# A change to a kernel

A Trainium2 kernel in Tile for eight cores. Each change is traced through the code before it is run; then its result is given, and at the end why.

## The reference

~~~python
import numpy as np
import jax
import jax.numpy as jnp
def _softmax(x, axis=-1):
    return jax.nn.softmax(x, axis=axis)
def _gelu(x):
    return jax.nn.gelu(x, approximate=True)
def _silu(x):
    return jax.nn.silu(x)
def _sigmoid(x):
    return jax.nn.sigmoid(x)
def _layernorm(x, axis=-1, eps=1e-05):
    m = jnp.mean(x, axis=axis, keepdims=True)
    v = jnp.var(x, axis=axis, keepdims=True)
    return (x - m) / jnp.sqrt(v + eps)
def _scatter_add(tgt, idx, src, axis=0):
    return tgt.at[idx].add(src)
def _segment_sum(src, seg, n):
    return jax.ops.segment_sum(src, seg, n)
kernel_name = 'mk_sandwich_d1_jaxref_r4_6669b2'
def setup_float32(seed: int=0):
    np.random.seed(seed)
    _w = jnp.asarray
    def _L0_attn_setup():
        import math
        import jax, jax.numpy as jnp
        import numpy as np
        B, S, D, H, DH = (2, 512, 256, 16, 64)
        INNER = H * DH
        def _l2norm(t):
            n = jnp.linalg.norm(t, axis=-1, keepdims=True)
            return t / jnp.maximum(n, 1e-12)
        key = jax.random.key(0)
        k0, k1, k2, k3 = jax.random.split(key, 4)
        x = jax.random.normal(k0, (B, S, D), dtype=jnp.float32)
        w_q = jax.random.normal(k1, (D, INNER), dtype=jnp.float32) * 0.02
        w_kv = jax.random.normal(k2, (D, 2 * INNER), dtype=jnp.float32) * 0.02
        w_out = jax.random.normal(k3, (INNER, D), dtype=jnp.float32) * 0.02
        b_out = jnp.zeros((D,), dtype=jnp.float32)
        scale_init = -math.log(math.log2(S ** 2 - S))
        scale = jnp.full((1, H, 1, 1), scale_init, dtype=jnp.float32)
        return {'x': x, 'w_q': w_q, 'w_kv': w_kv, 'w_out': w_out, 'b_out': b_out, 'scale': scale}
    _L0_attn_in = _L0_attn_setup()
    def _L0_ffn_setup():
        import jax, jax.numpy as jnp
        import numpy as np
        D_IN, D_HID = (256, 1024)
        def _ternary(key, shape):
            return jax.random.randint(key, shape, -1, 2).astype(jnp.float32)
        def _tlin(x, w, s):
            return jnp.einsum('bsi,oi->bso', x, w) * s
        key = jax.random.key(0)
        ks = jax.random.split(key, 12)
        inv = lambda fan: 1.0 / np.sqrt(fan).astype(np.float32)
        return {'x': jax.random.normal(ks[0], (4, 512, D_IN), dtype=jnp.float32), 'w1_w': _ternary(ks[1], (D_HID, D_IN)), 'w1_s': jax.random.uniform(ks[2], (D_HID,), dtype=jnp.float32) * inv(D_IN), 'w2_w': _ternary(ks[3], (D_HID, D_IN)), 'w2_s': jax.random.uniform(ks[4], (D_HID,), dtype=jnp.float32) * inv(D_IN), 'h1_w': _ternary(ks[5], (D_HID, D_HID)), 'h1_s': jax.random.uniform(ks[6], (D_HID,), dtype=jnp.float32) * inv(D_HID), 'h2_w': _ternary(ks[7], (D_HID, D_HID)), 'h2_s': jax.random.uniform(ks[8], (D_HID,), dtype=jnp.float32) * inv(D_HID), 'w3_w': _ternary(ks[9], (D_IN, D_HID)), 'w3_s': jax.random.uniform(ks[10], (D_IN,), dtype=jnp.float32) * inv(D_HID)}
    _L0_ffn_in = _L0_ffn_setup()
    _d = {'L0_attn_x': _L0_attn_in['x'], 'L0_attn_w_q': _L0_attn_in['w_q'], 'L0_attn_w_kv': _L0_attn_in['w_kv'], 'L0_attn_w_out': _L0_attn_in['w_out'], 'L0_attn_b_out': _L0_attn_in['b_out'], 'L0_attn_scale': _L0_attn_in['scale'], 'L0_ffn_w1_w': _L0_ffn_in['w1_w'], 'L0_ffn_w1_s': _L0_ffn_in['w1_s'], 'L0_ffn_w2_w': _L0_ffn_in['w2_w'], 'L0_ffn_w2_s': _L0_ffn_in['w2_s'], 'L0_ffn_h1_w': _L0_ffn_in['h1_w'], 'L0_ffn_h1_s': _L0_ffn_in['h1_s'], 'L0_ffn_h2_w': _L0_ffn_in['h2_w'], 'L0_ffn_h2_s': _L0_ffn_in['h2_s'], 'L0_ffn_w3_w': _L0_ffn_in['w3_w'], 'L0_ffn_w3_s': _L0_ffn_in['w3_s']}
    _x0 = _d['L0_attn_x']
    _d['L0_attn_x'] = jax.random.normal(jax.random.fold_in(jax.random.key(0), 1), (8, 512, 256), dtype=_x0.dtype)
    del _x0
    return _d
def reference_float32(L0_attn_x, L0_attn_w_q, L0_attn_w_kv, L0_attn_w_out, L0_attn_b_out, L0_attn_scale, L0_ffn_w1_w, L0_ffn_w1_s, L0_ffn_w2_w, L0_ffn_w2_s, L0_ffn_h1_w, L0_ffn_h1_s, L0_ffn_h2_w, L0_ffn_h2_s, L0_ffn_w3_w, L0_ffn_w3_s):
    def _L0_attn_ref(x, w_q, w_kv, w_out, b_out, scale):
        import math
        import jax, jax.numpy as jnp
        import numpy as np
        B, S, D, H, DH = (2, 512, 256, 16, 64)
        INNER = H * DH
        def _l2norm(t):
            n = jnp.linalg.norm(t, axis=-1, keepdims=True)
            return t / jnp.maximum(n, 1e-12)
        b, s, _ = x.shape
        h = scale.shape[1]
        q = (x @ w_q).reshape(b, s, h, -1).transpose(0, 2, 1, 3)
        kv = x @ w_kv
        k, v = jnp.split(kv, 2, axis=-1)
        k = k.reshape(b, s, h, -1).transpose(0, 2, 1, 3)
        v = v.reshape(b, s, h, -1).transpose(0, 2, 1, 3)
        q = _l2norm(q) * jnp.exp(scale)
        k = _l2norm(k)
        sim = jnp.einsum('bhid,bhjd->bhij', q, k)
        attn = jax.nn.softmax(sim, axis=-1)
        out = jnp.einsum('bhij,bhjd->bhid', attn, v)
        out = out.transpose(0, 2, 1, 3).reshape(b, s, h * out.shape[-1])
        return out @ w_out + b_out
    def _L0_ffn_ref(x, w1_w, w1_s, w2_w, w2_s, h1_w, h1_s, h2_w, h2_s, w3_w, w3_s):
        import jax, jax.numpy as jnp
        import numpy as np
        D_IN, D_HID = (256, 1024)
        def _ternary(key, shape):
            return jax.random.randint(key, shape, -1, 2).astype(jnp.float32)
        def _tlin(x, w, s):
            return jnp.einsum('bsi,oi->bso', x, w) * s
        h = jax.nn.silu(_tlin(x, w1_w, w1_s)) * _tlin(x, w2_w, w2_s)
        h = jax.nn.gelu(_tlin(h, h1_w, h1_s), approximate=False)
        h = jax.nn.gelu(_tlin(h, h2_w, h2_s), approximate=False)
        return _tlin(h, w3_w, w3_s)
    x = L0_attn_x
    x = x + _layernorm(_L0_attn_ref(_layernorm(x, axis=-1), L0_attn_w_q, L0_attn_w_kv, L0_attn_w_out, L0_attn_b_out, L0_attn_scale), axis=-1)
    x = x + _layernorm(_L0_ffn_ref(_layernorm(x, axis=-1), L0_ffn_w1_w, L0_ffn_w1_s, L0_ffn_w2_w, L0_ffn_w2_s, L0_ffn_h1_w, L0_ffn_h1_s, L0_ffn_h2_w, L0_ffn_h2_s, L0_ffn_w3_w, L0_ffn_w3_s), axis=-1)
    return x
_drawn_inputs = setup_float32
def setup_float32(seed=0):
    import zlib
    import numpy as np
    out = dict(_drawn_inputs(seed))
    spreads = {'L0_attn_b_out': (0.0, 0.1), 'L0_attn_scale': (-2.8902151584625244, 0.2)}
    factors = {}
    for name, (base, spread) in spreads.items():
        noise = np.random.default_rng([zlib.crc32(name.encode()), seed]).standard_normal(out[name].shape)
        drawn = base * np.exp(spread * noise) if base else spread * noise
        out[name] = jnp.asarray(drawn.astype(out[name].dtype))
    for name, factor in factors.items():
        out[name] = (out[name] * factor).astype(out[name].dtype)
    return out
def setup_inputs():
    return {k: jnp.asarray(v).astype(jnp.bfloat16) for k, v in setup_float32(0).items()}
def reference(**inputs):
    out = reference_float32(**{k: v.astype(jnp.float32) for k, v in inputs.items()})
    return jax.tree.map(lambda v: v.astype(jnp.bfloat16), out)
~~~

## The kernel

This version passes the check below.

~~~python
import concourse.bass as bass
from concourse import mybir
from concourse.masks import make_identity
AF = mybir.ActivationFunctionType
ALU = mybir.AluOpType
BF = mybir.dt.bfloat16
F32 = mybir.dt.float32
SHARD = ("core_a", "core_b", "hbm")
ALL = [list(range(8))]
PSUM = bass.MemoryType.PSUM
ENG = mybir.EngineType
def input_shard_spec():
    return {
        "L0_attn_x": (SHARD, None, None),
        "L0_ffn_w1_w": (SHARD, None),
        "L0_ffn_w2_w": (SHARD, None),
        "L0_ffn_h1_w": (SHARD, None),
        "L0_ffn_h2_w": (SHARD, None),
        "L0_ffn_w3_w": (None, SHARD),
    }
def kernel(tc, ins, outs):
    nc = tc.nc
    I = {k.replace("L0_", ""): v[tuple(slice(None) for _ in v.shape)] for k, v in ins.items()}
    out = outs[0]
    from contextlib import ExitStack
    with ExitStack() as ctx:
        cst = ctx.enter_context(tc.tile_pool(name="cst", bufs=1))
        x_sb = cst.tile([128, 4, 256], BF, name="x_sb")
        x_d = I["attn_x"][0].rearrange("(t p) d -> p t d", p=128)
        nc.sync.dma_start(out=x_sb[:, 0:2, :], in_=x_d[:, 0:2, :])
        nc.scalar.dma_start(out=x_sb[:, 2:4, :], in_=x_d[:, 2:4, :])
        wq = cst.tile([128, 2, 1024], BF, name="wq")
        wk = cst.tile([128, 2, 1024], BF, name="wk")
        wv = cst.tile([128, 2, 1024], BF, name="wv")
        wq_d = I["attn_w_q"].rearrange("(k p) n -> p k n", p=128)
        wkv_d = I["attn_w_kv"].rearrange("(k p) n -> p k n", p=128)
        nc.sync.dma_start(out=wq[:, :, 0:512], in_=wq_d[:, :, 0:512])
        nc.scalar.dma_start(out=wk[:, :, 0:512], in_=wkv_d[:, :, 0:512])
        nc.sync.dma_start(out=wv[:, :, 0:512], in_=wkv_d[:, :, 1024:1536])
        nc.sync.dma_start(out=wq[:, :, 512:1024], in_=wq_d[:, :, 512:1024])
        nc.sync.dma_start(out=wk[:, :, 512:1024], in_=wkv_d[:, :, 512:1024])
        nc.sync.dma_start(out=wv[:, :, 512:1024], in_=wkv_d[:, :, 1536:2048])
        raw12 = cst.tile([128, 512], BF, name="raw12")
        rawh1 = cst.tile([128, 1024], BF, name="rawh1")
        rawh2 = cst.tile([128, 1024], BF, name="rawh2")
        raw3 = cst.tile([128, 2, 128], BF, name="raw3")
        nc.sync.dma_start(out=raw12[:, 0:256], in_=I["ffn_w1_w"])
        nc.sync.dma_start(out=raw12[:, 256:512], in_=I["ffn_w2_w"])
        nc.sync.dma_start(out=rawh1[:], in_=I["ffn_h1_w"])
        nc.sync.dma_start(out=rawh2[:], in_=I["ffn_h2_w"])
        nc.sync.dma_start(out=raw3[:], in_=I["ffn_w3_w"].rearrange("(a p) i -> p a i", p=128))
        wo = cst.tile([128, 8, 256], BF, name="wo")
        nc.sync.dma_start(out=wo[:], in_=I["attn_w_out"].rearrange("(k p) n -> p k n", p=128))
        ident = cst.tile([128, 128], BF, name="ident")
        make_identity(nc, ident[:])
        scl = cst.tile([128, 16], BF, name="scl")
        nc.gpsimd.dma_start(out=scl[:], in_=I["attn_scale"].rearrange("a h b c -> (a b c) h").to_broadcast([128, 16]))
        srow = cst.tile([34, 128], BF, name="srow")
        for n, nm in enumerate(("w1_s", "w2_s", "h1_s", "h2_s")):
            nc.sync.dma_start(out=srow[n * 8:n * 8 + 8, :], in_=I["ffn_" + nm].rearrange("(a p) -> a p", p=128))
        nc.sync.dma_start(out=srow[32:34, :], in_=I["ffn_w3_s"].rearrange("(a p) -> a p", p=128))
        bo = cst.tile([128, 256], BF, name="bo")
        nc.gpsimd.memset(bo[:], 0.0)
        nc.sync.dma_start(out=bo[0:1, :], in_=I["attn_b_out"].rearrange("(a n) -> a n", a=1))
        warm = cst.tile([128, 512], BF, name="warm")
        nc.vector.memset(warm[:], 0.0)
        ones1 = cst.tile([128, 128], BF, name="ones1")
        nc.vector.memset(ones1[:], 1.0)
        sel2 = cst.tile([128, 2], BF, name="sel2")
        nc.vector.memset(sel2[:], 0.0)
        nc.vector.memset(sel2[0:64, 0:1], 1.0)
        nc.vector.memset(sel2[64:128, 1:2], 1.0)
        nhalf = cst.tile([128, 4], F32, name="nhalf")
        nc.vector.memset(nhalf[:], -0.5)
        rbs = [cst.tile([128, 4, 128], BF, name=f"rb{i}") for i in range(2)]
        for t in rbs:
            nc.gpsimd.memset(t[:], 0.0)
        V = cst.tile([128, 4, 16, 65], BF, name="V")
        nc.gpsimd.memset(V[:, :, :, 64:65], 1.0)
        selT = cst.tile([128, 4, 128], BF, name="selT")
        G1 = cst.tile([128, 8, 512], BF, name="G1")
        G2 = cst.tile([128, 8, 1024], BF, name="G2")
        G3 = cst.tile([128, 8, 1280], BF, name="G3")
        loc1 = cst.tile([128, 512], BF, name="loc1")
        loc2 = cst.tile([128, 1024], BF, name="loc2")
        loc3 = cst.tile([128, 1280], BF, name="loc3")
        ev = [cst.tile([128, 8, 256], BF, name=f"ev{t}") for t in range(4)]
        ev.append(cst.tile([64, 8, 256], BF, name="ev4"))
        scol = cst.tile([128, 34], F32, name="scol")
        hs1 = cst.tile([128, 8], F32, name="hs1")
        s12 = cst.tile([128, 8], F32, name="s12")
        qk = ctx.enter_context(tc.tile_pool(name="qk", bufs=1))
        wrk = ctx.enter_context(tc.tile_pool(name="wrk", bufs=2))
        sml = ctx.enter_context(tc.tile_pool(name="sml", bufs=4))
        ps = ctx.enter_context(tc.tile_pool(name="ps", bufs=2, space=PSUM))
        evd = nc.dram_tensor("evd", [128, 8, 1024], BF)
        cc = ctx.enter_context(tc.collective(replica_groups=ALL, shared_outs=[G1[:], G2[:], G3[:]] + [e[:] for e in ev] + [evd[:]], sems=9))
        ctx.enter_context(tc.manual_schedule(engines={ENG.PE, ENG.Activation, ENG.DVE, ENG.Pool}))
        nc.scalar.preload_act_table_set("natural_log_exp_and_others")
        def pj(shape, dt, name):
            return ps.tile(shape, dt, name=name, tag="pj", bufs=3)
        def allgather(i, dst, src):
            cc.remote_dma_broadcast_einops(dst[:], src, remote_sem=cc.sems[i], repeat="R p f -> S p R f")
            cc.wait_inc(cc.sems[i], 16, acquire=[dst[:]])
        OT = qk.tile([128, 8, 512], BF, name="OT")
        qh = qk.tile([128, 8, 512], BF, name="qh")
        kh = qk.tile([128, 8, 512], BF, name="kh")
        wps = ps.tile([128, 512], F32, name="wps", tag="O", bufs=1)
        def warmup(n):
            for _ in range(n):
                nc.tensor.matmul(wps[:], lhsT=ones1[:], rhs=warm[:], start=True, stop=True)
        warmup(7)
        xnT = cst.tile([128, 2, 512], BF, name="xnT")
        raws, sqs, rTs, pts = {}, {}, {}, {}
        def Amm(g, i, tag="pj", lo=0, n=512):
            pp, a = i // 2, i % 2
            w = wk if a else wq
            p = 2 * g + pp
            if (a, p) not in pts:
                pts[a, p] = ps.tile([128, 512], F32, name="pt", tag=tag, bufs=3 if tag == "pj" else 2)
            pt = pts[a, p]
            for k in range(2):
                nc.tensor.matmul(pt[:, lo:lo + n], lhsT=w[:, k, p * 128:(p + 1) * 128], rhs=xnT[:, k, lo:lo + n], start=(k == 0), stop=(k == 1))
        def Aev(g, i):
            pp, a = i // 2, i % 2
            p = 2 * g + pp
            pt = pts.pop((a, p))
            raw = wrk.tile([128, 512], BF, name="raw", bufs=8)
            if g >= 1 and i == 3:
                nc.vector.tensor_copy(out=raw[:], in_=pt[:])
            else:
                nc.scalar.copy(raw[:], pt[:])
            raws[a, p] = raw
            sq = wrk.tile([128, 512], BF, name="sq", bufs=5)
            eng = nc.gpsimd if g >= 1 and i in (0, 1) else nc.vector
            eng.tensor_tensor(out=sq[:], in0=raw[:], in1=raw[:], op=ALU.mult)
            sqs[a, p] = sq
        def A(g, i, tag="pj"):
            Amm(g, i, tag)
            Aev(g, i)
        mv = cst.tile([128, 4, 2], F32, name="mv")
        xn = cst.tile([128, 4, 256], BF, name="xn")
        for c in range(2):
            sts = [sml.tile([128, 6], F32, name="st") for _ in range(2)]
            for t in range(2):
                nc.vector.bn_stats(out=sts[t][:], in_=x_sb[:, 2 * c + t, :])
            for t in range(2):
                nc.vector.bn_aggr(out=mv[:, 2 * c + t, :], in_=sts[t][:])
            for t in (2 * c, 2 * c + 1):
                nc.vector.tensor_scalar(out=xn[:, t, :], in0=x_sb[:, t, :], scalar1=mv[:, t, 0:1], scalar2=None, op0=ALU.subtract)
            tp = pj([128, 2, 256], BF, "tpx")
            for t in range(2):
                for k in range(2):
                    nc.tensor.transpose(tp[:, k, t * 128:(t + 1) * 128], xn[:, 2 * c + t, k * 128:(k + 1) * 128], ident[:])
            nc.scalar.copy(xnT[:, :, c * 256:(c + 1) * 256], tp[:])
            if c == 0:
                Amm(0, 0, "S", 0, 256)
                Amm(0, 1, "S", 0, 256)
        var = cst.tile([128, 4, 1], F32, name="var")
        nc.vector.tensor_scalar(out=var[:], in0=mv[:, :, 1:2], scalar1=1e-5, scalar2=None, op0=ALU.add)
        irs2 = cst.tile([128, 4, 1], F32, name="irs2")
        nc.vector.reciprocal(out=irs2[:], in_=var[:])
        rs = cst.tile([128, 4, 1], F32, name="rs")
        nc.scalar.activation(rs[:], var[:], AF.Ln)
        nc.scalar.activation(rs[:], rs[:], AF.Exp, scale=-0.5)
        rsk = cst.tile([128, 4, 1], F32, name="rsk")
        nc.vector.tensor_scalar(out=rsk[:], in0=rs[:], scalar1=1024.0, scalar2=None, op0=ALU.mult)
        for b in range(4):
            nc.vector.tensor_copy(out=selT[:, b, :].rearrange("p (h d) -> p h d", d=64), in_=ident[:, 2 * b:2 * b + 2].unsqueeze(2).to_broadcast([128, 2, 64]))
        esc = cst.tile([128, 16], F32, name="esc")
        rse = cst.tile([128, 4, 16], F32, name="rse")
        def Bss(g):
            ss = pj([128, 4, 8], F32, "ss")
            for pp in range(2):
                for a in range(2):
                    c = a * 4 + pp * 2
                    for t in range(4):
                        nc.tensor.matmul(ss[:, t, c:c + 2], lhsT=sqs[a, 2 * g + pp][:, t * 128:(t + 1) * 128], rhs=sel2[:], start=True, stop=True)
            sm = sml.tile([128, 4, 8], F32, name="sm")
            nc.vector.tensor_tensor(out=sm[:], in0=ss[:], in1=irs2[:].to_broadcast([128, 4, 8]), op=ALU.mult)
            nc.vector.tensor_scalar(out=sm[:], in0=sm[:], scalar1=1e-24, scalar2=None, op0=ALU.max)
            sms[g] = sm
        sms = {}
        def Brs(g):
            sm = sms.pop(g)
            nc.scalar.activation(sm[:], sm[:], AF.Ln, scale=float(2 ** 20))
            r = sml.tile([128, 4, 8], F32, name="r")
            nc.scalar.activation(r[:], sm[:], AF.Exp, scale=-0.5)
            rb = rbs[g % 2]
            nc.vector.tensor_tensor(out=rb[:, :, 0:4], in0=r[:, :, 0:4], in1=rse[:, :, g * 4:(g + 1) * 4], op=ALU.mult)
            nc.vector.tensor_tensor(out=rb[:, :, 4:8], in0=r[:, :, 4:8], in1=rsk[:].to_broadcast([128, 4, 4]), op=ALU.mult)
        def Btr(g):
            rb = rbs[g % 2]
            tr = pj([128, 512], BF, "tr")
            for t in range(4):
                nc.tensor.transpose(tr[:, t * 128:(t + 1) * 128], rb[:, t, :], ident[:])
            rT = wrk.tile([128, 512], BF, name="rT", bufs=2)
            nc.vector.tensor_copy(out=rT[:], in_=tr[:])
            rTs[g] = rT
        def C(g, pp):
            for a, dst in ((0, qh), (1, kh)):
                p = 2 * g + pp
                bc = pj([128, 512], F32, "bc")
                nc.tensor.matmul(bc[:], lhsT=selT[:, a * 2 + pp, :], rhs=rTs[g][:], start=True, stop=True)
                nc.vector.tensor_tensor(out=dst[:, p, :], in0=bc[:], in1=raws[a, p][:], op=ALU.mult)
        vts = {}
        def vmm(hh, t, tag="pj"):
            pt = ps.tile([128, 512], F32, name="pt", tag=tag, bufs=3 if tag == "pj" else 2)
            for k in range(2):
                nc.tensor.matmul(pt[:], lhsT=xnT[:, k, t * 128:(t + 1) * 128], rhs=wv[:, k, hh * 512:(hh + 1) * 512], start=(k == 0), stop=(k == 1))
            vts[hh, t] = pt
        def vev(hh, t):
            dst = V[:, t, hh * 8:(hh + 1) * 8, 0:64]
            src = vts.pop((hh, t))[:].rearrange("p (h d) -> p h d", d=64)
            if hh == 1 or t == 2:
                nc.vector.tensor_scalar(out=dst, in0=src, scalar1=rs[:, t, :], scalar2=None, op0=ALU.mult)
            else:
                nc.scalar.mul(dst, src, rs[:, t, :])
        def vproj(hh, t):
            vmm(hh, t)
            vev(hh, t)
        UN = [(0, 0), (0, 1), (1, 0), (0, 2), (0, 3), (1, 1), (0, 4), (0, 5), (1, 2), (0, 6), (0, 7), (1, 3), (1, 4), (1, 5), (1, 6), (1, 7)]
        PTs, osbs = {}, {}
        def S(n, jj):
            c, p = UN[n]
            if jj == 0:
                PTs[n] = wrk.tile([128, 2, 2, 2, 256], BF, name="PT", bufs=3)
            s = ps.tile([128, 2, 2, 256], F32, name="S", tag="S", bufs=2)
            for j in range(2):
                for hh in range(2):
                    sl = slice(hh * 64, hh * 64 + 64)
                    jt = jj * 2 + j
                    nc.tensor.matmul(s[:, hh, j, :], lhsT=kh[sl, p, jt * 128:(jt + 1) * 128], rhs=qh[sl, p, c * 256:(c + 1) * 256], start=True, stop=True)
            nc.scalar.activation(PTs[n][:, jj], s[:], AF.Exp, scale=30.0)
        def AV(n, tag="O"):
            c, p = UN[n]
            PT = PTs.pop(n)
            osb = wrk.tile([128, 2, 128], BF, name="osb")
            O = ps.tile([128, 2, 2, 65], F32, name="O", tag=tag, bufs=1 if tag == "O" else 3)
            for hh in range(2):
                for t in range(2):
                    for j in range(4):
                        nc.tensor.matmul(O[:, hh, t, :], lhsT=PT[:, j // 2, hh, j % 2, t * 128:(t + 1) * 128], rhs=V[:, j, 2 * p + hh, :], start=(j == 0), stop=(j == 3))
            ri = sml.tile([128, 2, 2, 1], F32, name="ri")
            nc.vector.reciprocal(out=ri[:], in_=O[:, :, :, 64:65])
            nc.vector.tensor_tensor(out=osb[:].rearrange("p t (h d) -> p h t d", d=64), in0=O[:, :, :, 0:64], in1=ri[:].to_broadcast([128, 2, 2, 64]), op=ALU.mult)
            osbs[n] = osb
        def TO(n):
            c, p = UN[n]
            osb = osbs.pop(n)
            tp = pj([128, 256], BF, "tpo")
            for t in range(2):
                nc.tensor.transpose(tp[:, t * 128:(t + 1) * 128], osb[:, t, :], ident[:])
            nc.vector.tensor_copy(out=OT[:, p, c * 256:(c + 1) * 256], in_=tp[:])
        def tblocks(dst, blocks):
            tw = pj([128, 1024], BF, "tw")
            n = len(blocks)
            for b, src in enumerate(blocks):
                nc.tensor.transpose(tw[:, b * 128:(b + 1) * 128], src, ident[:])
            nc.vector.tensor_copy(out=dst, in_=tw[:, 0:n * 128])
        def scales():
            ts = pj([128, 34], BF, "ts")
            nc.tensor.transpose(ts[:], srow[:], ident[0:34, 0:34])
            nc.vector.tensor_copy(out=scol[:], in_=ts[:])
            nc.vector.tensor_scalar(out=hs1[:], in0=scol[:, 0:8], scalar1=0.5, scalar2=None, op0=ALU.mult)
            nc.vector.tensor_tensor(out=s12[:], in0=hs1[:], in1=scol[:, 8:16], op=ALU.mult)
            for a in range(2):
                nc.vector.tensor_scalar(out=raw3[:, a, :], in0=raw3[:, a, :], scalar1=scol[:, 32 + a:33 + a], scalar2=None, op0=ALU.mult)
        def W(i):
            if i == 0:
                tblocks(loc1[:], [raw12[:, b * 128:(b + 1) * 128] for b in range(4)])
                allgather(0, G1, loc1[:])
            elif i == 1 or i == 2:
                o = (i - 1) * 512
                tblocks(loc2[:, o:o + 512], [rawh1[:, o + b * 128:o + (b + 1) * 128] for b in range(4)])
                if i == 2:
                    allgather(1, G2, loc2[:])
            elif i == 3:
                tblocks(loc3[:, 0:512], [rawh2[:, b * 128:(b + 1) * 128] for b in range(4)])
            elif i == 4:
                tblocks(loc3[:, 512:1024], [rawh2[:, b * 128:(b + 1) * 128] for b in range(4, 8)])
                tblocks(loc3[:, 1024:1280], [raw3[:, a, :] for a in range(2)])
                allgather(2, G3, loc3[:])
        x2 = cst.tile([128, 4, 256], F32, name="x2")
        xb = cst.tile([128, 4, 256], F32, name="xb")
        xn2T = cst.tile([128, 2, 512], BF, name="xn2T")
        def stats2(srcs, n=2):
            m = sml.tile([128, n, 2], F32, name=f"m{n}")
            sts = [sml.tile([128, 6], F32, name="st") for _ in range(n)]
            for i in range(n):
                nc.vector.bn_stats(out=sts[i][:], in_=srcs[i])
            for i in range(n):
                nc.vector.bn_aggr(out=m[:, i, :], in_=sts[i][:])
            r = sml.tile([128, n, 1], F32, name=f"rst{n}")
            nc.vector.tensor_scalar(out=r[:], in0=m[:, :, 1:2], scalar1=1e-5, scalar2=None, op0=ALU.add)
            nc.gpsimd.tensor_tensor(out=r[:], in0=r[:], in1=nhalf[:, 0:n].unsqueeze(2), op=ALU.pow)
            return m, r
        ys, L = {}, {}
        def OP(c, t):
            if t == 0:
                ys[c] = pj([128, 2, 256], F32, "y")
            y = ys[c]
            for p in range(8):
                nc.tensor.matmul(y[:, t, :], lhsT=OT[:, p, c * 256 + t * 128:c * 256 + (t + 1) * 128], rhs=wo[:, p, :], start=(p == 0), stop=False)
            nc.tensor.matmul(y[:, t, :], lhsT=ones1[:], rhs=bo[:], start=False, stop=True)
        def LN(c, step):
            y = ys[c]
            T = 2 * c
            if step == 0:
                L[c] = stats2([y[:, 0, :], y[:, 1, :]])
            elif step == 1:
                m, r = L[c]
                for t in range(2):
                    nc.vector.scalar_tensor_tensor(out=x2[:, T + t, :], in0=y[:, t, :], scalar=r[:, t, :], in1=x_sb[:, T + t, :], op0=ALU.mult, op1=ALU.add)
                mr = sml.tile([128, 2, 1], F32, name="mr")
                nc.vector.tensor_tensor(out=mr[:], in0=m[:, :, 0:1], in1=r[:], op=ALU.mult)
                m2, r2 = stats2([x2[:, T, :], x2[:, T + 1, :]])
                L[c] = (mr, m2, r2)
            elif step == 2:
                mr, m2, r2 = L[c]
                nb = sml.tile([128, 2, 1], F32, name="nb")
                nc.vector.scalar_tensor_tensor(out=nb[:], in0=m2[:, :, 0:1], scalar=-1.0, in1=r2[:], op0=ALU.mult, op1=ALU.mult)
                xn2 = wrk.tile([128, 2, 256], BF, name="xn2")
                if c == 1:
                    nc.scalar.activation(xn2[:, 0, :], x2[:, T, :], AF.Identity, scale=r2[:, 0, :], bias=nb[:, 0, :])
                for t in range(c, 2):
                    nc.vector.tensor_scalar(out=xn2[:, t, :], in0=x2[:, T + t, :], scalar1=r2[:, t, :], scalar2=nb[:, t, :], op0=ALU.mult, op1=ALU.add)
                for t in range(2):
                    nc.gpsimd.tensor_tensor(out=xb[:, T + t, :], in0=x2[:, T + t, :], in1=mr[:, t, :].to_broadcast([128, 256]), op=ALU.subtract)
                L[c] = xn2
            else:
                xn2 = L[c]
                tp = pj([128, 2, 256], BF, "tp2")
                for t in range(2):
                    for k in range(2):
                        nc.tensor.transpose(tp[:, k, t * 128:(t + 1) * 128], xn2[:, t, k * 128:(k + 1) * 128], ident[:])
                nc.scalar.copy(xn2T[:, :, c * 256:(c + 1) * 256], tp[:])
        h = [[[cst.tile([128, 256], BF, name=f"h{l}_{c}_{m}") for m in range(8)] for c in range(2)] for l in range(2)]
        h.append(h[0])
        def w12(c, m):
            cs = slice(c * 256, (c + 1) * 256)
            if m % 2 == 0:
                z = ps.tile([128, 2, 256], F32, name="zz", tag="S", bufs=2)
            else:
                z = pj([128, 2, 256], F32, "zz")
            z1, z2 = z[:, 0, :], z[:, 1, :]
            for k in range(2):
                nc.tensor.matmul(z1, lhsT=G1[:, m, k * 128:(k + 1) * 128], rhs=xn2T[:, k, cs], start=(k == 0), stop=(k == 1))
            for k in range(2):
                nc.tensor.matmul(z2, lhsT=G1[:, m, 256 + k * 128:256 + (k + 1) * 128], rhs=xn2T[:, k, cs], start=(k == 0), stop=(k == 1))
            th = wrk.tile([128, 256], F32, name="th", bufs=3)
            nc.scalar.activation(th[:], z1, AF.Tanh, scale=hs1[:, m:m + 1])
            if m % 2 == 0:
                u = wrk.tile([128, 256], F32, name="u", bufs=3)
                nc.vector.scalar_tensor_tensor(out=u[:], in0=th[:], scalar=1.0, in1=z1, op0=ALU.add, op1=ALU.mult)
                nc.vector.scalar_tensor_tensor(out=h[0][c][m][:], in0=z2, scalar=s12[:, m:m + 1], in1=u[:], op0=ALU.mult, op1=ALU.mult)
            else:
                z2s = wrk.tile([128, 256], BF, name="z2s", bufs=2)
                nc.scalar.mul(z2s[:], z2, s12[:, m:m + 1])
                ub = wrk.tile([128, 256], BF, name="ub", bufs=2)
                nc.vector.scalar_tensor_tensor(out=ub[:], in0=th[:], scalar=1.0, in1=z1, op0=ALU.add, op1=ALU.mult)
                nc.vector.tensor_tensor(out=h[0][c][m][:], in0=z2s[:], in1=ub[:], op=ALU.mult)
        def hid(l, c, ms, lo=0, n=256):
            G = G2 if l == 1 else G3
            ms = list(ms)
            zs = {}
            def mm(m, ks):
                if m not in zs:
                    zs[m] = pj([128, n], F32, "z")
                for k in ks:
                    nc.tensor.matmul(zs[m][:], lhsT=G[:, m, k * 128:(k + 1) * 128], rhs=h[l - 1][c][k][:, lo:lo + n], start=(k == 0), stop=(k == 7))
            for m in ms:
                if m == 0 and len(ms) > 1:
                    mm(0, range(7))
                    mm(1, range(7))
                    mm(0, [7])
                elif m == 1 and 0 in ms:
                    mm(1, [7])
                else:
                    mm(m, range(8))
                col = 8 + l * 8 + m
                nc.scalar.activation(h[l][c][m][:, lo:lo + n], zs[m][:], AF.Gelu, scale=scol[:, col:col + 1])
        fin = cst.tile([128, 4, 256], BF, name="fin")
        yy = {}
        TILES = [(0, 128), (128, 128), (256, 128), (384, 64), (448, 64)]
        def w3(i):
            lo, n = TILES[i]
            t, o = lo // 128, lo % 128
            yy[i] = ps.tile([128, 256], F32, name="y3", tag="S", bufs=2)
            for k in range(8):
                nc.tensor.matmul(yy[i][o:o + n, :], lhsT=h[2][t // 2][k][:, lo % 256:lo % 256 + n], rhs=G3[:, k, 1024:1280], start=(k == 0), stop=(k == 7))
        def fin_ln(i):
            lo, n = TILES[i]
            t, o = lo // 128, lo % 128
            P = slice(o, o + n)
            y = yy[i][P, :]
            st = sml.tile([128, 6], F32, name="st")
            nc.vector.bn_stats(out=st[P], in_=y)
            m = sml.tile([128, 2], F32, name="m1")
            nc.vector.bn_aggr(out=m[P], in_=st[P])
            r = sml.tile([128, 1], F32, name="rst1")
            nc.vector.tensor_scalar(out=r[P], in0=m[P, 1:2], scalar1=1e-5, scalar2=None, op0=ALU.add)
            nc.gpsimd.tensor_tensor(out=r[P], in0=r[P], in1=nhalf[P, 0:1], op=ALU.pow)
            tmp = wrk.tile([128, 256], F32, name="tmp")
            nc.vector.tensor_scalar(out=tmp[P], in0=y, scalar1=m[P, 0:1], scalar2=None, op0=ALU.subtract)
            nc.vector.scalar_tensor_tensor(out=fin[P, t, :], in0=tmp[P], scalar=r[P], in1=xb[P, t, :], op0=ALU.mult, op1=ALU.add)
        def send(i):
            lo, n = TILES[i]
            t, o = lo // 128, lo % 128
            P = slice(o, o + n)
            e = ev[i][0:n]
            cc.remote_dma_broadcast_einops(e, fin[P, t, :], remote_sem=cc.sems[3 + i], repeat="R p f -> S p R f")
            cc.wait_inc(cc.sems[3 + i], 16, acquire=[e])
            nc.sync.dma_start(out=out[:, lo:lo + n, :].rearrange("r p d -> p r d"), in_=e)
        flag = cst.tile([1, 1], mybir.dt.int32, name="flag")
        regs = {}
        def unsafe_flag():
            mx = sml.tile([1, 1], F32, name="mx")
            nc.vector.tensor_reduce(out=mx[:], in_=scl[0:1, :], axis=mybir.AxisListType.X, op=ALU.max)
            nc.vector.tensor_scalar(out=flag[:], in0=mx[:], scalar1=-100.0, scalar2=None, op0=ALU.is_gt)
        def load_flag():
            regs["unsafe"] = nc.values_load(flag[0:1, 0:1], min_val=0, max_val=1)
        def max_attention():
            with tc.For_i(0, 8, 1) as i:
                p = bass.ds(i, 1)
                osf = wrk.tile([128, 4, 128], BF, name="osf", tag="raw", bufs=8)
                qc = wrk.tile([128, 512], BF, name="qc", tag="raw", bufs=8)
                nc.vector.tensor_copy(out=qc[:], in_=qh[:, p, :].rearrange("d o i -> d (o i)"))
                kc = wrk.tile([128, 512], BF, name="kc", tag="raw", bufs=8)
                nc.vector.tensor_copy(out=kc[:], in_=kh[:, p, :].rearrange("d o i -> d (o i)"))
                vc = wrk.tile([128, 4, 2, 65], BF, name="vc", bufs=1)
                nc.vector.tensor_copy(out=vc[:], in_=V[:, :, bass.ds(2 * i, 2), :])
                for hh in range(2):
                    sl = slice(hh * 64, hh * 64 + 64)
                    for it in range(4):
                        isl = slice(it * 128, (it + 1) * 128)
                        s = ps.tile([128, 512], F32, name="Sf", tag="S", bufs=2)
                        nc.tensor.matmul(s[:], lhsT=qc[sl, isl], rhs=kc[sl, :], start=True, stop=True)
                        nm = sml.tile([128, 1], F32, name="nm")
                        nc.vector.tensor_reduce(out=nm[:], in_=s[:], axis=mybir.AxisListType.X, op=ALU.max, negate=True)
                        P = wrk.tile([128, 512], BF, name="Pf", tag="raw", bufs=8)
                        nc.scalar.activation(P[:], s[:], AF.Exp, bias=nm[:])
                        tp = pj([128, 512], BF, "tpf")
                        for j in range(4):
                            nc.tensor.transpose(tp[:, j * 128:(j + 1) * 128], P[:, j * 128:(j + 1) * 128], ident[:])
                        PT = wrk.tile([128, 4, 128], BF, name="PTf", tag="sq", bufs=5)
                        nc.vector.tensor_copy(out=PT[:].rearrange("p a b -> p (a b)"), in_=tp[:])
                        O = ps.tile([128, 65], F32, name="Of", tag="O", bufs=1)
                        for j in range(4):
                            nc.tensor.matmul(O[:], lhsT=PT[:, j, :], rhs=vc[:, j, hh, :], start=(j == 0), stop=(j == 3))
                        ri = sml.tile([128, 1], F32, name="rif")
                        nc.vector.reciprocal(out=ri[:], in_=O[:, 64:65])
                        nc.vector.tensor_scalar(out=osf[:, it, sl], in0=O[:, 0:64], scalar1=ri[:], scalar2=None, op0=ALU.mult)
                tp = pj([128, 512], BF, "tpf")
                for it in range(4):
                    nc.tensor.transpose(tp[:, it * 128:(it + 1) * 128], osf[:, it, :], ident[:])
                nc.vector.tensor_copy(out=OT[:, p, :].rearrange("d o i -> d (o i)"), in_=tp[:])
        Amm(0, 0, "S", 256, 256)
        Aev(0, 0)
        Amm(0, 1, "S", 256, 256)
        Aev(0, 1)
        A(0, 2)
        A(0, 3)
        vmm(0, 0, "S")
        vmm(0, 1, "S")
        nc.scalar.activation(esc[:], scl[:], AF.Exp)
        nc.vector.tensor_tensor(out=rse[:], in0=rsk[:].to_broadcast([128, 4, 16]), in1=esc[:].unsqueeze(1).to_broadcast([128, 4, 16]), op=ALU.mult)
        Bss(0)
        Brs(0)
        unsafe_flag()
        vev(0, 0)
        A(1, 0)
        vev(0, 1)
        A(1, 1)
        Btr(0)
        Amm(1, 2)
        C(0, 0)
        Aev(1, 2)
        fill = {
            0: [lambda: C(0, 1), lambda: A(1, 3), lambda: vproj(0, 2)],
            1: [lambda: vproj(0, 3), lambda: Bss(1), lambda: Brs(1)],
            2: [lambda: A(2, 0)],
            3: [lambda: Btr(1), lambda: vproj(1, 0)],
            4: [lambda: C(1, 0), lambda: A(2, 1)],
            5: [lambda: C(1, 1), lambda: A(2, 2)],
            7: [lambda: Bss(2), lambda: Brs(2), lambda: vproj(1, 1)],
            8: [lambda: A(3, 0)],
            9: [lambda: Btr(2), lambda: vproj(1, 2)],
            10: [lambda: C(2, 0), lambda: A(3, 1)],
            11: [lambda: C(2, 1), lambda: A(3, 2)],
            12: [lambda: A(3, 3)],
            13: [lambda: Bss(3), lambda: Brs(3), lambda: vproj(1, 3)],
            6: [lambda: A(2, 3), load_flag],
            14: [lambda: nc.scalar.preload_act_table_set("exp_and_others"), scales],
            15: [lambda: Btr(3)],
            16: [lambda: C(3, 0)],
            17: [lambda: C(3, 1)],
            19: [lambda: W(0)],
            20: [lambda: W(1)],
            21: [lambda: W(2)],
            22: [lambda: W(3)],
            23: [lambda: W(4)],
            24: [lambda: TO(10), lambda: OP(0, 0)],
            25: [lambda: OP(0, 1)],
            26: [lambda: LN(0, 0)],
            28: [lambda: LN(0, 1)],
            30: [lambda: LN(0, 2)],
            31: [lambda: LN(0, 3)],
        }
        for n in range(16):
            S(n, 0)
            if n < 0:
                S(n, 1)
            for f in fill.get(2 * n, ()):
                f()
            if n >= 0:
                S(n, 1)
            if n >= 2 and n != 12:
                TO(n - 2)
            if n >= 1:
                AV(n - 1)
            for f in fill.get(2 * n + 1, ()):
                f()
        AV(15, "pj")
        TO(14)
        w12(0, 0)
        w12(0, 1)
        TO(15)
        w12(0, 2)
        w12(0, 3)
        w12(0, 4)
        nc.scalar.preload_act_table_set("gelu_and_others")
        OP(1, 0)
        w12(0, 5)
        w12(0, 6)
        w12(0, 7)
        OP(1, 1)
        LN(1, 0)
        LN(1, 1)
        hid(1, 0, range(0, 3))
        LN(1, 2)
        hid(1, 0, range(3, 6))
        LN(1, 3)
        hid(1, 0, range(6, 8))
        w12(1, 0)
        for m in range(1, 8):
            w12(1, m)
            hid(2, 0, [m - 1])
        hid(2, 0, [7])
        hid(1, 1, [0, 1], 0, 128)
        w3(0)
        w3(1)
        fin_ln(0)
        send(0)
        fin_ln(1)
        send(1)
        hid(1, 1, range(2, 8), 0, 128)
        hid(2, 1, range(8), 0, 128)
        hid(1, 1, [0, 1], 128, 128)
        w3(2)
        fin_ln(2)
        send(2)
        hid(1, 1, range(2, 8), 128, 128)
        hid(2, 1, range(8), 128, 64)
        hid(2, 1, [0, 1], 192, 64)
        w3(3)
        fin_ln(3)
        send(3)
        hid(2, 1, range(2, 8), 192, 64)
        w3(4)
        fin_ln(4)
        send(4)
        with tc.If(regs["unsafe"] > 0):
            max_attention()
            for c in range(2):
                OP(c, 0)
                OP(c, 1)
                for step in range(4):
                    LN(c, step)
                for m in range(8):
                    w12(c, m)
                hid(1, c, range(8))
                hid(2, c, range(8))
            for i in range(5):
                w3(i)
                fin_ln(i)
            cc.remote_dma_broadcast_einops(evd[:], fin[:].rearrange("p t d -> p (t d)"), remote_sem=cc.sems[8], repeat="R p f -> S p R f")
            cc.wait_inc(cc.sems[8], 16, acquire=[evd[:]])
            for t in range(4):
                nc.sync.dma_start(out=out[:, t * 128:(t + 1) * 128, :].rearrange("r p d -> p r d"), in_=evd[:, :, t * 256:(t + 1) * 256])
~~~

## The check

Each version is built for the chip and then run in the instruction-level simulator with its race detector on. The run must end, and the outputs must be finite and agree with the reference within bounds. A version can fail by a data race, a semaphore race, a deadlock, NaN or inf, wrong values, a read of memory that it has not written, or a refusal by the build. The simulator fills memory that was never written with NaN and refuses most reads of bytes that still belong to an earlier tile. Tile gives a tile its slot at its first write; tiles of one tag take their slots in the order in which the code first writes them, while other ready work may be reordered; a deadlock over slots is found when the kernel is built.

## Change 1, to the kernel above

~~~diff
--- before.py
+++ after.py
@@ -570,7 +570,7 @@
         w3(4)
         fin_ln(4)
         send(4)
-        with tc.If(regs["unsafe"] > 0):
+        with tc.If(regs["unsafe"] > 5):
             max_attention()
             for c in range(2):
                 OP(c, 0)
~~~

### Trace

1. The diff has one hunk. `tc.If(regs["unsafe"] > 0)` becomes `tc.If(regs["unsafe"] > 5)`. It touches the condition on one register value. It decides whether `max_attention()`, a second pass of `OP`, `LN`, `w12`, `hid`, `w3` and `fin_ln`, the broadcast on `cc.sems[8]` into `evd`, and four last DMAs into `out` run. No tile, tag, shape or index changes.

2. What can the register hold? `unsafe_flag` reduces `scl[0:1, :]` to `mx`, then writes `flag` with `scalar1=-100.0, ... op0=ALU.is_gt`. A comparison gives 0 or 1. `load_flag` reads it with `min_val=0, max_val=1`. `L0_attn_scale` is drawn as -2.890 * exp(0.2 * noise), so its 16 values lie roughly between -4.5 and -1.8, all above -100. The flag is 1 on every core.

3. Before: 1 > 0, so the block ran, and its last DMAs overwrote all 512 rows of `out`. After: 1 > 5 is false, so the block is skipped on all eight cores. What stays in `out` is what `send(0)` to `send(4)` stored.

4. Do those sends cover the output? `TILES` is (0,128), (128,128), (256,128), (384,64), (448,64), which sums to 512 rows. Each `send(i)` writes `out[:, lo:lo + n, :]` from `ev[i]` after `cc.wait_inc(cc.sems[3 + i], 16, acquire=[e])`. Every row is written, so nothing unwritten reaches the output.

5. Does skipping strand a wait? `cc.sems[8]` is raised and awaited only inside the block, and all cores skip alike. No sender or receiver is left alone. `evd` is written and read only there. Nothing after the block depends on it, and skipping removes writes rather than adding any, so no new race or hang appears.

6. Could the build refuse a comparison with 5 for a value bounded by 1? The operand is an ordinary integer constant in the same form as 0. The printed lines show no range check on it.

7. Is the first pass equal to the block's result? `Brs` forms `r` = 2^-10 / norm, since Ln is scaled by 2^20 and Exp by -0.5. `rsk` = 1024 * rs, and `rse` = rsk * exp(scale). So `qh` is the unit query times exp(scale), and `kh` is the unit key, exactly the reference's q and k. The reference then takes softmax of q·k with factor 1.

8. In `S`, the line is `nc.scalar.activation(PTs[n][:, jj], s[:], AF.Exp, scale=30.0)`. The Trainium skill's ScalarE page states that ACTIVATE computes func(scale * in + bias), so logits are multiplied by 30. In `max_attention` it is `nc.scalar.activation(P[:], s[:], AF.Exp, bias=nm[:])`, factor 1. Does any factor 1/30 cancel this? `esc`, `rsk` and `selT` (ones from `ident`) contain none. Only the skipped block produced the right softmax.

9. Does it produce inf? exp(scale) is at most about 0.17, and |q·k| at most that, so 30 times it is about 5. Exp stays finite and sums are positive. The values are finite.

10. How large is the error? With 64 dimensions a cosine has spread about 0.125; times 0.055 this is 0.007 in the reference and about 0.21 after the 30, up to about 0.5 for heads with larger scale. Weights move by 20 to 50 percent. V has spread about 0.32, and a near-uniform mean over 512 keys has about 0.014. The reweighting moves each head output by about 0.005, including the correlation of k and v through shared x. After `wo` that is about 0.003 to 0.004.

11. That could seem harmless beside `b_out` with spread 0.1, which dominates `y`. Layernorm divides by about 0.1, so the error becomes about 0.03 to 0.04 per element, on nearly every element, with larger tails. The FFN branch adds somewhat more. Output spread is about 1.5, so the relative error is some 2 to 3 percent, well above bf16 rounding of about 0.2 to 0.4 percent. The bounds are not printed.

12. Weighing: build, ordering and coverage give no fault. The certain effect is that the correcting pass never runs and the output carries a softmax with logits 30 times too large. The forecast is finite but wrong values; the remaining doubt is a tolerance loose enough to absorb a few percent, because the bias damps the attention term.

Verdict before the run: it gives wrong values (chance of passing: 20 in 100).

### Result

The version gave wrong values.

~~~text
AssertionError: relative error 2.951762e-02 > 2e-2
assert 0.029517624116689338 < 0.02
~~~

## Trying a fix

Step 8 found it: with `max_attention()` skipped, the output rests on `scale=30.0` in `S`. The message's 2.951762e-02 against 2e-2 is the 2 to 3 percent of step 11. The first pass needs factor 1, since `qh` and `kh` already carry norms and exp(scale).

~~~diff
--- before.py
+++ after.py
@@ -232,5 +232,5 @@
                     jt = jj * 2 + j
                     nc.tensor.matmul(s[:, hh, j, :], lhsT=kh[sl, p, jt * 128:(jt + 1) * 128], rhs=qh[sl, p, c * 256:(c + 1) * 256], start=True, stop=True)
-            nc.scalar.activation(PTs[n][:, jj], s[:], AF.Exp, scale=30.0)
+            nc.scalar.activation(PTs[n][:, jj], s[:], AF.Exp, scale=1.0)
         def AV(n, tag="O"):
             c, p = UN[n]
~~~

With factor 1 the first pass computes the reference's softmax, and `OP`, `LN`, `w12`, `hid`, `w3` and `fin_ln` are the ones the block also used, apart from the column splits. Logits of at most about 0.17 need no maximum subtracted here. No tile, order or count changes. The skipped block stays skipped, so a second slip in `AV`, `TO` or the split `hid` calls would now show, but their indices agree with the reference. Chance of passing: 93 in 100.

The patched version passed the check.

The run confirms that factor 1 in `S` brings the first pass within 2e-2 with `max_attention()` still skipped; the patched version was not run on a chip. It cures the fault without adding order. It gives up nothing of the change, but the guard stays dead: `> 5` cannot hold for a flag of 0 or 1. For scales far above the drawn ones, `Exp` without a maximum subtracted could overflow. For a guard that fires for such scales and not for the drawn ones, the threshold `scalar1=-100.0` and `> 5` would have to be mended together.

## Why change 1 failed

The rule that decides the case is ACTIVATE's formula together with the code: a `scale=` multiplies every logit before `Exp`, so, as the reference's logits have factor 1 and `qh` and `kh` already carry the rest, a factor other than 1 is right only where another line cancels it, and none does here. What protected the line before the change was the block, which recomputed the attention without the factor and stored over the first pass's rows. Restoring `> 0` alone would only cover the bad path again. A chip would compute the same wrong softmax (not run).

The trace in hindsight. The forecast was right. Step 8 decided it, on steps 2 and 3. Two estimates are off. Step 10, "up to about 0.5": at step 2's upper end of -1.8, exp(scale) is 0.165, and 0.125 * 0.165 * 30 is about 0.62. Step 11, "Output spread is about 1.5": x plus two unit-variance layernorms gives about 1.73; 0.035 from attention and a likely similar FFN share then give about 2.9 percent, near the message. Step 5's "awaited only inside the block" is false: the end of the kernel also waits for every announced count, and it passes here because the join pads the skipped arm's count on `cc.sems[8]`. Step 6 left open a builder check that is not printed; the run reaching the comparison settles it. Step 11's unprinted bound is now 2e-2. The patched version passes with the block still skipped, which bears out steps 4 and 5 on coverage and on the absence of a hang.

To carry over. When a change to a condition disables a block that overwrites earlier results, work out the flag's possible values and compare the exposed path with the reference, factor by factor, down to the `scale=` of each activation.
